# A change to a kernel

A Trainium2 kernel in Tile. Each change is traced through the code before it is run; then its result is given, and at the end why.

## The reference

~~~python
import numpy as np
import jax
import jax.numpy as jnp
def _softmax(x, axis=-1):
    return jax.nn.softmax(x, axis=axis)
def _gelu(x):
    return jax.nn.gelu(x, approximate=True)
def _silu(x):
    return jax.nn.silu(x)
def _sigmoid(x):
    return jax.nn.sigmoid(x)
def _layernorm(x, axis=-1, eps=1e-5):
    m = jnp.mean(x, axis=axis, keepdims=True)
    v = jnp.var(x, axis=axis, keepdims=True)
    return (x - m) / jnp.sqrt(v + eps)
def _scatter_add(tgt, idx, src, axis=0):
    return tgt.at[idx].add(src)
def _segment_sum(src, seg, n):
    return jax.ops.segment_sum(src, seg, n)
kernel_name = 'mk_conv_preact_d2_conv_nchw256_d268d0'
def setup_inputs(seed: int = 0):
    np.random.seed(seed)
    _w = jnp.asarray
    def _rec_inputs():
        import jax
        import jax.numpy as jnp
        _gk = jax.random.key(seed)
        x = 7.22e-05 + 1 * jax.random.normal(jax.random.fold_in(_gk, 1), (32, 256, 32, 32), jnp.float32)
        return x
    x = _rec_inputs()
    def _L0_conv_setup():
        import jax, jax.numpy as jnp
        import numpy as np
        EXP_BITS = 5
        MAN_BITS = 10
        STRIDE = 1
        PAD = 1
        def float_quantize(x, exp_bits=EXP_BITS, man=MAN_BITS):
            emax = 2 ** (exp_bits - 1) - 1
            emin = 1 - emax
            ax = jnp.abs(x)
            e = jnp.floor(jnp.log2(jnp.where(ax > 0, ax, 1.0)))
            e = jnp.clip(e, emin, emax)
            scale = jnp.exp2(e - man)
            q = jnp.round(x / scale) * scale
            maxval = (2.0 - 2.0 ** (-man)) * 2.0 ** emax
            q = jnp.clip(q, -maxval, maxval)
            return jnp.where(ax > 0, q, jnp.zeros_like(x))
        def quant_gemm(a, b):
            return float_quantize(float_quantize(a) @ float_quantize(b))
        def _unfold(x, kh, kw):
            p = jax.lax.conv_general_dilated_patches(x, (kh, kw), (STRIDE, STRIDE), [(PAD, PAD), (PAD, PAD)])
            B, CK, Ho, Wo = p.shape
            a = p.reshape(B, CK, Ho * Wo).transpose(0, 2, 1)
            return (a, Ho, Wo)
        key = jax.random.key(seed)
        k1, k2, k3 = jax.random.split(key, 3)
        B, C, H, W = (32, 256, 32, 32)
        O, K = (256, 3)
        fan_in = C * K * K
        bound = 1.0 / np.sqrt(fan_in)
        x = jax.random.normal(k1, (B, C, H, W), dtype=jnp.float32)
        weight = jax.random.uniform(k2, (O, C, K, K), dtype=jnp.float32, minval=-bound, maxval=bound)
        bias = jax.random.uniform(k3, (O,), dtype=jnp.float32, minval=-bound, maxval=bound)
        return {'x': x, 'weight': weight, 'bias': bias}
    _L0_conv_all = _L0_conv_setup()
    _L0_conv_in = {k: v for k, v in _L0_conv_all.items() if k in ('weight', 'bias', )}
    del _L0_conv_all
    def _L1_conv_setup():
        import jax, jax.numpy as jnp
        import numpy as np
        K = 7
        PAD = 3
        G = 16
        GC = 16
        BN_EPS = 1e-05
        key = jax.random.key(seed)
        ks = jax.random.split(key, 6)
        C = 256
        Cr = C // 4
        O2 = K * K * G
        x = jax.random.normal(ks[0], (4, C, 56, 56), dtype=jnp.float32)
        w1 = jax.random.normal(ks[1], (Cr, C), dtype=jnp.float32) * (1.0 / np.sqrt(C))
        bn_gamma = jnp.ones((Cr,), dtype=jnp.float32)
        bn_beta = jnp.zeros((Cr,), dtype=jnp.float32)
        bn_mean = jax.random.normal(ks[2], (Cr,), dtype=jnp.float32) * 0.1
        bn_var = jax.random.uniform(ks[3], (Cr,), dtype=jnp.float32, minval=0.5, maxval=1.5)
        w2 = jax.random.normal(ks[4], (O2, Cr), dtype=jnp.float32) * (1.0 / np.sqrt(Cr))
        b2 = jnp.zeros((O2,), dtype=jnp.float32)
        return {'x': x, 'w1': w1, 'bn_gamma': bn_gamma, 'bn_beta': bn_beta, 'bn_mean': bn_mean, 'bn_var': bn_var, 'w2': w2, 'b2': b2}
    _L1_conv_all = _L1_conv_setup()
    _L1_conv_in = {k: v for k, v in _L1_conv_all.items() if k in ('w1', 'bn_gamma', 'bn_beta', 'bn_mean', 'bn_var', 'w2', 'b2', )}
    del _L1_conv_all
    return {
        "x": x,
        "L0_conv_weight": _L0_conv_in["weight"],
        "L0_conv_bias": _L0_conv_in["bias"],
        "L1_conv_w1": _L1_conv_in["w1"],
        "L1_conv_bn_gamma": _L1_conv_in["bn_gamma"],
        "L1_conv_bn_beta": _L1_conv_in["bn_beta"],
        "L1_conv_bn_mean": _L1_conv_in["bn_mean"],
        "L1_conv_bn_var": _L1_conv_in["bn_var"],
        "L1_conv_w2": _L1_conv_in["w2"],
        "L1_conv_b2": _L1_conv_in["b2"],
    }
def reference(x, L0_conv_weight, L0_conv_bias, L1_conv_w1, L1_conv_bn_gamma, L1_conv_bn_beta, L1_conv_bn_mean, L1_conv_bn_var, L1_conv_w2, L1_conv_b2):
    import jax
    import jax.numpy as jnp
    def _L0_conv_ref(x, weight, bias):
        import jax, jax.numpy as jnp
        import numpy as np
        EXP_BITS = 5
        MAN_BITS = 10
        STRIDE = 1
        PAD = 1
        def float_quantize(x, exp_bits=EXP_BITS, man=MAN_BITS):
            emax = 2 ** (exp_bits - 1) - 1
            emin = 1 - emax
            ax = jnp.abs(x)
            e = jnp.floor(jnp.log2(jnp.where(ax > 0, ax, 1.0)))
            e = jnp.clip(e, emin, emax)
            scale = jnp.exp2(e - man)
            q = jnp.round(x / scale) * scale
            maxval = (2.0 - 2.0 ** (-man)) * 2.0 ** emax
            q = jnp.clip(q, -maxval, maxval)
            return jnp.where(ax > 0, q, jnp.zeros_like(x))
        def quant_gemm(a, b):
            return float_quantize(float_quantize(a) @ float_quantize(b))
        def _unfold(x, kh, kw):
            p = jax.lax.conv_general_dilated_patches(x, (kh, kw), (STRIDE, STRIDE), [(PAD, PAD), (PAD, PAD)])
            B, CK, Ho, Wo = p.shape
            a = p.reshape(B, CK, Ho * Wo).transpose(0, 2, 1)
            return (a, Ho, Wo)
        B = x.shape[0]
        O, C, kh, kw = weight.shape
        a, Ho, Wo = _unfold(x, kh, kw)
        a2 = a.reshape(B * Ho * Wo, C * kh * kw)
        w2 = weight.reshape(O, -1)
        out = quant_gemm(a2, w2.T) + bias[None, :]
        out = out.reshape(B, Ho * Wo, O).transpose(0, 2, 1)
        return out.reshape(B, O, Ho, Wo)
    def _L1_conv_ref(x, w1, bn_gamma, bn_beta, bn_mean, bn_var, w2, b2):
        import jax, jax.numpy as jnp
        import numpy as np
        K = 7
        PAD = 3
        G = 16
        GC = 16
        BN_EPS = 1e-05
        b, C, H, W = x.shape
        y = jnp.einsum('oc,bchw->bohw', w1, x)
        scale = bn_gamma * jax.lax.rsqrt(bn_var + BN_EPS)
        y = jax.nn.relu(y * scale[None, :, None, None] + (bn_beta - bn_mean * scale)[None, :, None, None])
        w = jnp.einsum('oc,bchw->bohw', w2, y) + b2[None, :, None, None]
        w = w.reshape(b, G, K * K, H, W)
        xp = jnp.pad(x, ((0, 0), (0, 0), (PAD, PAD), (PAD, PAD)))
        patches = jnp.stack([xp[:, :, i:i + H, j:j + W] for i in range(K) for j in range(K)], axis=2)
        patches = patches.reshape(b, G, GC, K * K, H, W)
        out = jnp.einsum('bgkhw,bgckhw->bgchw', w, patches)
        return out.reshape(b, C, H, W)
    def _gn(v, G=32, eps=1e-5):
        B_, C_, H_, W_ = v.shape
        g = v.reshape(B_, G, C_ // G, H_, W_)
        m = jnp.mean(g, axis=(2, 3, 4), keepdims=True)
        s = jnp.var(g, axis=(2, 3, 4), keepdims=True)
        return ((g - m) / jnp.sqrt(s + eps)).reshape(v.shape)
    def _ln_c(v, eps=1e-6):
        m = jnp.mean(v, axis=1, keepdims=True)
        s = jnp.var(v, axis=1, keepdims=True)
        return (v - m) / jnp.sqrt(s + eps)
    def _ln_t(v, eps=1e-5):
        m = jnp.mean(v, axis=-1, keepdims=True)
        s = jnp.var(v, axis=-1, keepdims=True)
        return (v - m) / jnp.sqrt(s + eps)
    def _to_tokens(v):
        B_, C_, H_, W_ = v.shape
        return v.reshape(B_, C_, H_ * W_).transpose(0, 2, 1)
    def _from_tokens(t, like):
        B_, C_, H_, W_ = like.shape
        return t.transpose(0, 2, 1).reshape(B_, C_, H_, W_)
    x = x + _L0_conv_ref(_gn(x), L0_conv_weight, L0_conv_bias)
    x = x + _L1_conv_ref(_gn(x), L1_conv_w1, L1_conv_bn_gamma, L1_conv_bn_beta, L1_conv_bn_mean, L1_conv_bn_var, L1_conv_w2, L1_conv_b2)
    return x
~~~

## The kernel

This version passes the check below.

~~~python
from contextlib import ExitStack
import concourse.bass as bass
import concourse.tile as tile
from concourse import mybir
from concourse.masks import make_identity
from concourse._compat import with_exitstack
F16 = mybir.dt.float16
F32 = mybir.dt.float32
AF = mybir.ActivationFunctionType
ALU = mybir.AluOpType
P = 128
B, C, H, W = 32, 256, 32, 32
N = H * W
NT = 512
RT = NT // W
CH = C // P
K0, PAD0 = 3, 1
K1, PAD1 = 7, 3
TAPS = K1 * K1
CR = 64
G = 16
GC = C // G
GN = 8
SQ = 32
GN_EPS = 1e-5
BN_EPS = 1e-5
F16_MAX = 65504.0
XR = 4
RG = 2
KP = P // RG
TR = RG * XR
SIDES = 2
JC = W // SIDES
K = H // TR
M = K * SIDES
WIN = XR + K1 - 1
WINC = JC + K1 - 1
WINI = JC + PAD1
WB = G * WIN
WPIX = K1 * WB + XR
SW = K1 * G
S = H + 2 * PAD1
T = 4
TW = P // T
PAIR = 3 * GC
PAIRS = G // 2
ROW = S * WPIX
WR = 4
NBAND = 3
SHARE = 4
NPIX = 6
RING = 24
FRONT = -56
LOAD = -63
LEAD = 18
@with_exitstack
def tile_quant_conv_then_involution(
    ctx: ExitStack,
    tc: tile.TileContext,
    x: bass.AP,
    w0: bass.AP,
    bias0: bass.AP,
    w1: bass.AP,
    bn_gamma: bass.AP,
    bn_beta: bass.AP,
    bn_mean: bass.AP,
    bn_var: bass.AP,
    w2: bass.AP,
    b2: bass.AP,
    out: bass.AP,
):
    nc = tc.nc
    PSUM = bass.MemoryType.PSUM
    const = ctx.enter_context(tc.tile_pool(name="const", bufs=1))
    xpool = ctx.enter_context(tc.tile_pool(name="xpool", bufs=5))
    small = ctx.enter_context(tc.tile_pool(name="small", bufs=2))
    work = ctx.enter_context(tc.tile_pool(name="work", bufs=2))
    dram = ctx.enter_context(tc.tile_pool(name="dram", bufs=1, space=bass.MemoryType.DRAM))
    ps_w = ctx.enter_context(tc.tile_pool(name="ps_w", bufs=1, space=PSUM))
    ps_acc = ctx.enter_context(tc.tile_pool(name="ps_acc", bufs=1, space=PSUM))
    ps_c = ctx.enter_context(tc.tile_pool(name="ps_c", bufs=1, space=PSUM))
    ps_m = ctx.enter_context(tc.tile_pool(name="ps_m", bufs=1, space=PSUM))
    def load_x(b):
        xt = xpool.tile([P, CH, N], F32, tag="x", name=f"x_{b}")
        for h in range(CH):
            nc.sync.dma_start(xt[:, h], x[b, h * P : (h + 1) * P])
        return xt
    def rsqrt(v, shape, tag):
        s = small.tile(shape, F32, tag=f"{tag}_s", name=f"{tag}_s")
        nc.scalar.activation(s, v, AF.Sqrt)
        r = small.tile(shape, F32, tag=f"{tag}_r", name=f"{tag}_r")
        nc.vector.reciprocal(r, s)
        t = small.tile(shape, F32, tag=f"{tag}_t", name=f"{tag}_t")
        nc.vector.tensor_mul(t, r, r)
        nc.vector.tensor_mul(t, t, v)
        nc.vector.tensor_scalar(t, t, -0.5, 1.5, ALU.mult, ALU.add)
        o = small.tile(shape, F32, tag=f"{tag}_o", name=f"{tag}_o")
        nc.vector.tensor_mul(o, r, t)
        return o
    x_tiles = {0: load_x(0)}
    ident = const.tile([P, P], F32, name="ident")
    make_identity(nc, ident)
    xq = const.tile([P, CH, H, W], F16, name="xq")
    eps = const.tile([P, 1], F32, name="eps")
    nc.gpsimd.memset(eps, GN_EPS)
    three_halves = const.tile([P, 1], F32, name="three_halves")
    nc.gpsimd.memset(three_halves, 1.5)
    sums_sb = [[[const.tile([P, SQ], F32, name=f"sums_{i}{l}{v}") for v in range(2)] for l in range(2)] for i in range(2)]
    for t in sum(sum(sums_sb, []), []):
        nc.gpsimd.memset(t, 0.0)
    y_sb = [const.tile([P, N // 2], F32, name=f"y_{i}") for i in range(2)]
    bands = [const.tile([P, SIDES, WINC * WB + XR], F32, name=f"band_{i}") for i in range(NBAND)]
    for t in bands[CH:]:
        nc.gpsimd.memset(t, 0.0)
    pixels = [const.tile([P, 2, PAIRS, PAIR], F32, name=f"pixels_{i}") for i in range(NPIX)]
    for t in pixels:
        nc.gpsimd.memset(t, 0.0)
    w_sb = const.tile([P, 2, RING, G, WIN], F32, name="w_sb")
    nc.vector.memset(w_sb, 0.0)
    wd = dram.tile([H, S, WPIX], F32, name="wd")
    acc = [ps_acc.tile([P, RG, NT], F32, name=f"acc_{d}") for d in range(SIDES)]
    wq = const.tile([P, CH, K0 * K0, C], F16, name="wq")
    for kh in range(CH):
        wf = bands[kh].rearrange("p d n -> p (d n)")[:, : K0 * K0 * C].rearrange("p (k c) -> p k c", c=C)
        nc.sync.dma_start(wf, w0[kh * P : (kh + 1) * P])
        nc.vector.tensor_scalar(wq[:, kh], wf, F16_MAX, -F16_MAX, ALU.min, ALU.max)
        nc.gpsimd.memset(bands[kh], 0.0)
    w2_sb = const.tile([P, K1, SW], F32, name="w2_sb")
    for i in range(2):
        nc.sync.dma_start(w2_sb[i * CR : (i + 1) * CR], w2)
    b2_sb = const.tile([P, 2, SW], F32, name="b2_sb")
    for dj in range(K1):
        t, e = divmod(dj, 2)
        nc.sync.dma_start(b2_sb[t * TW : (t + 1) * TW, e], b2[dj].partition_broadcast(TW))
    bias_sb = const.tile([P, CH], F32, name="bias_sb")
    nc.sync.dma_start(bias_sb, bias0.rearrange("(h p) -> p h", p=P))
    w1_sb = const.tile([P, CH, CR], F32, name="w1_sb")
    nc.sync.dma_start(w1_sb, w1.rearrange("(h p) o -> p h o", p=P))
    bn = const.tile([P, 4], F32, name="bn")
    for i, v in enumerate((bn_gamma, bn_beta, bn_mean, bn_var)):
        for r in range(2):
            nc.sync.dma_start(bn[r * CR : (r + 1) * CR, i : i + 1], v.unsqueeze(1))
    bn_ve = const.tile([P, 1], F32, name="bn_ve")
    nc.vector.tensor_scalar(bn_ve, bn[:, 3:4], BN_EPS, None, ALU.add)
    bn_r = rsqrt(bn_ve, [P, 1], "bn")
    bn_scale = const.tile([P, 1], F32, name="bn_scale")
    nc.vector.tensor_mul(bn_scale, bn[:, 0:1], bn_r)
    bn_shift = const.tile([P, 1], F32, name="bn_shift")
    nc.vector.tensor_mul(bn_shift, bn[:, 2:3], bn_scale)
    nc.vector.tensor_sub(bn_shift, bn[:, 1:2], bn_shift)
    for col, cols, at, n in (
        (0, S, K1 * WB, XR),
        (PAD1, PAD1, 0, PAD1 * WB),
        (W, PAD1, (K1 - PAD1) * WB, PAD1 * WB),
    ):
        to = bass.AP(
            tensor=wd.tensor,
            offset=wd.offset + col * WPIX + at,
            ap=[[ROW, H], [WPIX, cols], [1, n]],
        )
        nc.sync.dma_start(to, bands[NBAND - 1][:H, 0, :n].unsqueeze(1).to_broadcast([H, cols, n]))
    class GroupNorm:
        def __init__(self, b, layer):
            self.tiles = list(sums_sb[b % 2][layer])
        def begin(self, parts):
            self.parts = parts
            self.sums = self.tiles.pop(0)
        def add_up(self, src, part, h, n0, n1, func, bias=0.0):
            junk = work.tile([P, N], F16, tag="junk", name="junk", bufs=1)
            i = part * CH + h
            nc.scalar.activation(
                junk[:, n0:n1], src[:, h, n0:n1], func, bias=bias, accum_out=self.sums[:, i : i + 1]
            )
        def group(self):
            if self.parts == 2:
                nc.vector.tensor_add(self.sums[:, :CH], self.sums[:, :CH], self.sums[:, CH : 2 * CH])
            across = small.tile([P, SQ], F32, tag="across", name="across")
            nc.vector.transpose(across, self.sums)
            total = small.tile([P, SQ // GN], F32, tag="total", name="total")
            nc.vector.tensor_reduce(
                total, across.rearrange("p (g r) -> p g r", r=GN), mybir.AxisListType.X, ALU.add
            )
            back = small.tile([P, SQ], F32, tag="back", name="back")
            nc.vector.transpose(back, total.unsqueeze(2).to_broadcast([P, SQ // GN, GN]))
            return back[:, :CH]
        def means(self):
            self.m = small.tile([P, CH], F32, tag="mean", name="mean")
            nc.scalar.mul(self.m, self.group(), -1.0 / (GN * N))
        def squares(self, src):
            self.begin(1)
            for h in range(CH):
                self.add_up(src, 0, h, 0, N, AF.Square, self.m[:, h : h + 1])
        def variances(self):
            pv = self.group()
            self.s = small.tile([P, CH], F32, tag="s", name="s")
            nc.scalar.activation(self.s, pv, AF.Sqrt, bias=eps, scale=1.0 / (GN * N))
            self.ve = small.tile([P, CH], F32, tag="ve", name="ve")
            nc.scalar.activation(self.ve, pv, AF.Identity, bias=eps, scale=1.0 / (GN * N))
        def scales(self):
            self.r = small.tile([P, CH], F32, tag="r", name="r")
            nc.vector.reciprocal(self.r, self.s)
        def finish(self):
            t = small.tile([P, CH], F32, tag="t", name="t")
            nc.scalar.activation(t, self.r, AF.Square)
            w = small.tile([P, CH], F32, tag="w", name="w")
            for h in range(CH):
                nc.scalar.mul(w[:, h : h + 1], t[:, h : h + 1], self.ve[:, h : h + 1])
            u = small.tile([P, CH], F32, tag="u", name="u")
            nc.scalar.activation(u, w, AF.Identity, bias=three_halves, scale=-0.5)
            self.rstd = small.tile([P, CH], F32, tag="rstd", name="rstd")
            self.off = small.tile([P, CH], F32, tag="off", name="off")
            for h in range(CH):
                one = slice(h, h + 1)
                nc.scalar.mul(self.rstd[:, one], u[:, one], self.r[:, one])
                nc.scalar.mul(self.off[:, one], self.m[:, one], self.rstd[:, one])
        def apply(self, h, parts):
            one = slice(h, h + 1)
            for dst, src in parts:
                nc.scalar.activation(dst, src, AF.Identity, bias=self.off[:, one], scale=self.rstd[:, one])
    LATER = 1
    CONV = (9, 0, 9, 0)
    def front(b):
        xt = x_tiles[b]
        def stages(n):
            for _ in range(n):
                yield
        gn = GroupNorm(b, 0)
        gn.begin(1)
        for h in range(CH):
            gn.add_up(xt, 0, h, 0, N, AF.Identity)
            yield
        yield LATER
        gn.means()
        gn.squares(xt)
        yield from stages(3)
        yield LATER
        gn.variances()
        yield
        gn.scales()
        yield
        gn.finish()
        for h in range(CH):
            yield
            gn.apply(h, [(xq[:, h], xt[:, h].rearrange("p (r c) -> p r c", c=W))])
        gn = GroupNorm(b, 1)
        gn.begin(N // NT)
        units = [(nt, mh) for nt in range(N // NT) for mh in range(CH)]
        for s in range(4 * len(units) + 2):
            u, i = divmod(s, 4)
            if u < len(units):
                nt, mh = units[u]
                if i == 0:
                    pc = ps_c.tile([P, NT], F32, tag="pc", name="pc")
                for n in range(sum(CONV[:i]), sum(CONV[: i + 1])):
                    k = n if n < K0 * K0 else CH * K0 * K0 - 1 - n
                    kh, k = n // (K0 * K0), (k + K0 * K0 // 2) % (K0 * K0)
                    di, dj = k // K0 - PAD0, k % K0 - PAD0
                    r0, r1 = max(nt * RT, -di), min((nt + 1) * RT, H - di)
                    c0, c1 = max(0, -dj), min(W, W - dj)
                    nc.tensor.matmul(
                        pc.rearrange("p (r c) -> p r c", c=W)[:, r0 - nt * RT : r1 - nt * RT, c0:c1],
                        wq[:, kh, k, mh * P : (mh + 1) * P],
                        xq[:, kh, r0 + di : r1 + di, c0 + dj : c1 + dj],
                        start=n == 0,
                        stop=n == CH * K0 * K0 - 1,
                    )
            u, i = divmod(s - 3, 4)
            if 0 <= u < len(units) and i < 3:
                nt, mh = units[u]
                cols = slice(nt * NT, (nt + 1) * NT)
                if i == 0:
                    q = work.tile([P, NT], F16, tag="q", name="q", bufs=1)
                    nc.vector.tensor_scalar(q, pc, F16_MAX, -F16_MAX, ALU.min, ALU.max)
                elif i == 1:
                    nc.vector.scalar_tensor_tensor(
                        xt[:, mh, cols], q, bias_sb[:, mh : mh + 1], xt[:, mh, cols], ALU.add, ALU.add
                    )
                else:
                    gn.add_up(xt, nt, mh, nt * NT, (nt + 1) * NT, AF.Identity)
            yield
        yield LATER
        gn.means()
        gn.squares(xt)
        yield from stages(2)
        yield LATER
        gn.variances()
        yield
        gn.scales()
        yield from stages(2)
        gn.finish()
        xn = work.tile([P, CH, N], F32, tag="xn", name=f"xn_{b}", bufs=1)
        for h in range(CH):
            yield
            to = xn[:, h].rearrange("p (k d r j) -> p d k r j", d=SIDES, r=TR, j=JC)
            at = xt[:, h].rearrange("p (k r d j) -> p d k r j", d=SIDES, r=TR, j=JC)
            gn.apply(h, [(to[:, d], at[:, d]) for d in range(SIDES)])
        yield from stages(2)
        py = ps_m.tile([P, NT], F32, tag="m", name="py")
        for r0 in range(0, H, WR):
            cols = slice(r0 // 2 * W, (r0 + WR) // 2 * W)
            for kh in range(CH):
                px = xn[:, kh].rearrange("p (k d r j) -> p k r d j", d=SIDES, r=TR, j=JC)[:, r0 // TR]
                for i in range(2):
                    r = r0 % TR + 2 * i
                    nc.tensor.matmul(
                        py[i * CR : (i + 1) * CR, cols],
                        w1_sb[:, kh, :],
                        px[:, r : r + 2],
                        start=kh == 0,
                        stop=kh == CH - 1,
                    )
        nc.scalar.activation(y_sb[b % 2], py, AF.Relu, bias=bn_shift, scale=bn_scale)
        yield from stages(5)
        for m in range(0, M, 2):
            yield
            pt = ps_m.tile([P, 2, C], F32, tag="m", name="pt")
            for i in range(2):
                for h in range(CH):
                    nc.tensor.transpose(
                        pt[:, i, h * P : (h + 1) * P], xn[:, h, (m + i) * P : (m + i + 1) * P], ident
                    )
            to = pixels[(b * M + m) // 2 % NPIX].rearrange("p i a (v c) -> p (i a) v c", c=GC)
            nc.scalar.copy(to[:, :, ::2], pt.rearrange("p i (a v c) -> p (i a) v c", v=2, c=GC))
            yield
    def weights(b, r0):
        pws = [ps_w.tile([P, 2, 2, SW], F32, tag=f"pw{i}", name=f"pw{i}") for i in range(2)]
        for r in range(2):
            for t in range(T):
                for i in range(2):
                    half = slice(i * CR, (i + 1) * CR)
                    dj = slice(2 * t, min(2 * t + 2, K1))
                    nc.tensor.matmul(
                        pws[i][t * TW : (t + 1) * TW, r, : dj.stop - dj.start],
                        y_sb[b % 2][half, (r0 // 2 + r) * W : (r0 // 2 + r + 1) * W],
                        w2_sb[half, dj],
                        start=True,
                        stop=True,
                    )
        for i in range(2):
            for e in range(2):
                p = P if e == 0 else (K1 // 2) * TW
                for r, rows, d0, d1, at in ring_pieces(b, r0 + 2 * i):
                    to = w_sb[:p, e]
                    to = bass.AP(
                        tensor=to.tensor,
                        offset=to.offset + at * WB + K1 - 1 - d0,
                        ap=[to.ap[0], [WB, rows], [WB - 1, d1 - d0], [WIN, G]],
                    )
                    nc.vector.tensor_tensor(
                        to,
                        pws[i][:p, r : r + rows, e, d0 * G : d1 * G].rearrange("p r (d g) -> p r d g", g=G),
                        b2_sb[:p, e, d0 * G : d1 * G]
                        .unsqueeze(1)
                        .to_broadcast([p, rows, (d1 - d0) * G])
                        .rearrange("p r (d g) -> p r d g", g=G),
                        ALU.add,
                    )
    def ring_pieces(b, r0):
        def place(r, d):
            s = r0 + r + d - PAD1
            return (b * H + s) % RING if 0 <= s < H else None
        def together(d):
            return place(0, d) is not None and place(1, d) == place(0, d) + 1
        pieces = []
        for rows, ok in (
            ((0, 2), together),
            ((0, 1), lambda d: place(0, d) is not None and not together(d)),
            ((1, 1), lambda d: place(1, d) is not None and not together(d)),
        ):
            d = 0
            while d < K1:
                d0 = d
                while d < K1 and ok(d) and place(rows[0], d) == place(rows[0], d0) + d - d0:
                    d += 1
                if d > d0:
                    pieces.append((*rows, d0, d, place(rows[0], d0)))
                else:
                    d += 1
        return pieces
    def scatter(b, k):
        at = (b * H + k * TR) % RING
        for dj in range(K1):
            t, e = divmod(dj, 2)
            to = bass.AP(
                tensor=wd.tensor,
                offset=wd.offset + k * TR * ROW + dj * WPIX + (K1 - 1 - dj) * WB,
                ap=[[WPIX, TW], [ROW, TR], [1, WB]],
            )
            rows = w_sb[t * TW : (t + 1) * TW, e, at : at + TR]
            nc.sync.dma_start(to, rows.rearrange("p s g r -> p s (g r)"))
    def load_bands(b, k):
        band = bands[(b * K + k) % NBAND]
        for i in range(JC):
            j = i // 2 + i % 2 * JC // 2
            src = bass.AP(
                tensor=wd.tensor,
                offset=wd.offset + k * TR * ROW + (j + PAD1) * WPIX,
                ap=[[ROW - 1, TR], [JC * WPIX, SIDES], [1, WPIX]],
            )
            queue = nc.sync if i % SHARE == SHARE - 1 else nc.gpsimd
            queue.dma_start(band[j::JC, :, j * WB : j * WB + WPIX], src)
    def windows(b, m):
        k, d = divmod(m, SIDES)
        for g in range(RG):
            top = k * TR + g * XR - PAD1
            at = acc[d][:, g, : CH * WINI * WIN].rearrange("p (h j r) -> p h j r", h=CH, r=WIN)
            yield g, at, top, max(top, 0), min(top + WIN, H)
    def sums(b, m):
        k, d = divmod(m, SIDES)
        j0 = 0 if d else PAD1
        band = bands[(b * K + k) % NBAND][:, d]
        px = pixels[(b * K + k) % NPIX][:, d]
        for h in range(CH):
            for v in range(2):
                for g, at, top, f, l in windows(b, m):
                    p = slice(g * KP, (g + 1) * KP)
                    of = band[p, g * XR + j0 * WB : g * XR + (j0 + WINI) * WB]
                    of = of.rearrange("p (j g r) -> p j g r", g=G, r=WIN)
                    for t in range(T):
                        a = h * T + t
                        nc.tensor.matmul(
                            at[t * TW : (t + 1) * TW, h, :, f - top : l - top],
                            px[p, a, v * GC : v * GC + TW],
                            of[:, :, 2 * a + v, f - top : l - top],
                            start=(h, v) == (0, 0),
                            stop=(h, v) == (CH - 1, 1),
                        )
    def add_windows(b, m):
        d = m % SIDES
        to = x_tiles[b].rearrange("p h (r c) -> p h r c", c=W)
        j0 = d * (JC - PAD1)
        for g, at, top, f, l in windows(b, m):
            x_at = to[:, :, f:l, j0 : j0 + WINI]
            of = at.rearrange("p h j r -> p h r j")[:, :, f - top : l - top]
            nc.vector.tensor_tensor(x_at, of, x_at, ALU.add)
    def store(b, k):
        cols = slice(k * NT, (k + 1) * NT)
        nc.sync.dma_start(out[b].rearrange("(h p) n -> p h n", p=P)[:, :, cols], x_tiles[b][:, :, cols])
    per = 2 * M
    def due(n, lag):
        b, i = divmod(n - lag, per)
        return (b, i) if 0 <= b < B else (None, None)
    with tc.manual_schedule():
        fronts = {}
        for n in range(FRONT, B * per + 2):
            b, i = due(n, FRONT)
            if i == 0:
                fronts[b] = front(b)
            later = list(fronts)
            for part in range(2):
                for b in list(later):
                    got = next(fronts[b], fronts)
                    if got is fronts:
                        fronts.pop(b)
                    if got is not LATER:
                        later.remove(b)
            b, i = due(n, 0)
            if b is not None and i % 2 == 0:
                sums(b, i // 2)
            b, i = due(n, 1)
            if b is not None and i % 2 == 0:
                add_windows(b, i // 2)
                if i // 2 == M - 1:
                    store(b, 1)
                    x_tiles.pop(b)
            b, i = due(n, 2)
            if b is not None and i == 2 * (M - 1 - SIDES):
                store(b, 0)
            b, i = due(n, -LEAD)
            if b is not None and i % 2 == 0:
                weights(b, i // 2 * WR)
            b, i = due(n, -LEAD + 1)
            if b is not None and i % 2 == 0:
                for k in range(K):
                    if i // 2 == min((k + 1) * TR // WR, H // WR - 1):
                        scatter(b, k)
            b, i = due(n, LOAD)
            if i == 0 and b > 0:
                x_tiles[b] = load_x(b)
            b, i = due(n, 3 - 4 * NBAND)
            if b is not None and i % 4 == 0:
                load_bands(b, i // 4)
_OUT = (B, C, H, W)
def kernel(**inputs):
    import numpy as np
    import concourse.bacc as bacc
    from concourse.bass_utils import run_bass_kernel_spmd
    v = {name: np.asarray(a) for name, a in inputs.items()}
    w2 = v["L1_conv_w2"].reshape(G, K1, K1, CR).transpose(3, 2, 1, 0).reshape(CR, K1, K1 * G)
    b2 = v["L1_conv_b2"].reshape(G, K1, K1).transpose(2, 1, 0).reshape(K1, K1 * G)
    laid_out = {
        "x": v["x"].reshape(B, C, N),
        "w0": v["L0_conv_weight"].transpose(1, 2, 3, 0).reshape(C, K0 * K0, C),
        "bias0": v["L0_conv_bias"],
        "w1": v["L1_conv_w1"].T,
        "bn_gamma": v["L1_conv_bn_gamma"],
        "bn_beta": v["L1_conv_bn_beta"],
        "bn_mean": v["L1_conv_bn_mean"],
        "bn_var": v["L1_conv_bn_var"],
        "w2": w2,
        "b2": b2,
    }
    nc = bacc.Bacc("TRN2", target_bir_lowering=False, num_devices=1)
    arrays, args = {}, []
    for name, a in laid_out.items():
        a = np.ascontiguousarray(a)
        arrays[f"in_{name}"] = a
        args.append(nc.dram_tensor(f"in_{name}", a.shape, mybir.dt.from_np(a.dtype), kind="ExternalInput").ap())
    args.append(nc.dram_tensor("out_0", (B, C, N), F32, kind="ExternalOutput").ap())
    with tile.TileContext(nc) as tc:
        tile_quant_conv_then_involution(tc, *args)
    r = run_bass_kernel_spmd(nc, [arrays], core_ids=[0])
    return r.results[0]["out_0"].reshape(_OUT)
~~~

## The check

Each version is built for the chip and then run in the instruction-level simulator with its race detector on. The run must end, and the outputs must be finite and agree with the reference within bounds. A version can fail by a data race, a semaphore race, a deadlock, NaN or inf, wrong values, a read of memory that it has not written, or a refusal by the build. The simulator fills memory that was never written with NaN and refuses most reads of bytes that still belong to an earlier tile. Tile gives a tile its slot at its first write; tiles of one tag take their slots in the order in which the code first writes them, while other ready work may be reordered; a deadlock over slots is found when the kernel is built. The race detector takes semaphore waits and drains, with what follows from them, as order. Queue order serves between TensorE's matmuls and transposes, except in the row-tile case below; on another engine it does not order a compute instruction's write after an earlier compute instruction's read, whatever the distance. It also counts as data races, when nothing orders them, two engines on one PSUM bank and 32-partition quadrant, reads included; two matmuls from different row tiles of one tiling mode into one bank and quadrant; and two Pool instructions in which different Q7 cores both read or both write the same 16 partitions, the cores being counted from each operand's start partition. A wait on an engine's compute instruction covers its earlier compute instructions. Most reads of SBUF or PSUM bytes last written under another tensor's name are refused, padding included.

## Change 1, to the kernel above

~~~diff
--- before.py
+++ after.py
@@ -37,14 +37,14 @@
 WINC = JC + K1 - 1
 WINI = JC + PAD1
 WB = G * WIN
-WPIX = K1 * WB + XR
+WBP = WB + XR
+RUN = TR * WB
+SLOT = W + 1
 SW = K1 * G
-S = H + 2 * PAD1
 T = 4
 TW = P // T
 PAIR = 3 * GC
 PAIRS = G // 2
-ROW = S * WPIX
 WR = 4
 NBAND = 3
 SHARE = 4
@@ -108,8 +108,8 @@
     sums_sb = [[[const.tile([P, SQ], F32, name=f"sums_{i}{l}{v}") for v in range(2)] for l in range(2)] for i in range(2)]
     for t in sum(sum(sums_sb, []), []):
         nc.gpsimd.memset(t, 0.0)
-    y_sb = [const.tile([P, N // 2], F32, name=f"y_{i}") for i in range(2)]
-    bands = [const.tile([P, SIDES, WINC * WB + XR], F32, name=f"band_{i}") for i in range(NBAND)]
+    y_sb = const.tile([P, N // 2], F32, name="y")
+    bands = [const.tile([P, WINC, SIDES, WBP], F32, name=f"band_{i}") for i in range(NBAND)]
     for t in bands[CH:]:
         nc.gpsimd.memset(t, 0.0)
     pixels = [const.tile([P, 2, PAIRS, PAIR], F32, name=f"pixels_{i}") for i in range(NPIX)]
@@ -117,11 +117,11 @@
         nc.gpsimd.memset(t, 0.0)
     w_sb = const.tile([P, 2, RING, G, WIN], F32, name="w_sb")
     nc.vector.memset(w_sb, 0.0)
-    wd = dram.tile([H, S, WPIX], F32, name="wd")
+    wd = dram.tile([K, K1, SLOT, RUN], F32, name="wd")
     acc = [ps_acc.tile([P, RG, NT], F32, name=f"acc_{d}") for d in range(SIDES)]
     wq = const.tile([P, CH, K0 * K0, C], F16, name="wq")
     for kh in range(CH):
-        wf = bands[kh].rearrange("p d n -> p (d n)")[:, : K0 * K0 * C].rearrange("p (k c) -> p k c", c=C)
+        wf = bands[kh].rearrange("p c d n -> p (c d n)")[:, : K0 * K0 * C].rearrange("p (k c) -> p k c", c=C)
         nc.sync.dma_start(wf, w0[kh * P : (kh + 1) * P])
         nc.vector.tensor_scalar(wq[:, kh], wf, F16_MAX, -F16_MAX, ALU.min, ALU.max)
         nc.gpsimd.memset(bands[kh], 0.0)
@@ -148,17 +148,10 @@
     bn_shift = const.tile([P, 1], F32, name="bn_shift")
     nc.vector.tensor_mul(bn_shift, bn[:, 2:3], bn_scale)
     nc.vector.tensor_sub(bn_shift, bn[:, 1:2], bn_shift)
-    for col, cols, at, n in (
-        (0, S, K1 * WB, XR),
-        (PAD1, PAD1, 0, PAD1 * WB),
-        (W, PAD1, (K1 - PAD1) * WB, PAD1 * WB),
-    ):
-        to = bass.AP(
-            tensor=wd.tensor,
-            offset=wd.offset + col * WPIX + at,
-            ap=[[ROW, H], [WPIX, cols], [1, n]],
-        )
-        nc.sync.dma_start(to, bands[NBAND - 1][:H, 0, :n].unsqueeze(1).to_broadcast([H, cols, n]))
+    to = bass.AP(
+        tensor=wd.tensor, offset=wd.offset + W * RUN, ap=[[SLOT * RUN, K * K1], [RUN // TR, TR], [1, WB]]
+    )
+    nc.sync.dma_start(to, bands[NBAND - 1][: K * K1, 0].rearrange("p d n -> p (d n)")[:, :WB].unsqueeze(1).to_broadcast([K * K1, TR, WB]))
     class GroupNorm:
         def __init__(self, b, layer):
             self.tiles = list(sums_sb[b % 2][layer])
@@ -293,8 +286,8 @@
             yield
             to = xn[:, h].rearrange("p (k d r j) -> p d k r j", d=SIDES, r=TR, j=JC)
             at = xt[:, h].rearrange("p (k r d j) -> p d k r j", d=SIDES, r=TR, j=JC)
-            gn.apply(h, [(to[:, d], at[:, d]) for d in range(SIDES)])
-        yield from stages(2)
+            gn.apply(h, [(to[:, SIDES - 1 - d], at[:, d, :, :, ::-1]) for d in range(SIDES)])
+        yield from stages(3)
         py = ps_m.tile([P, NT], F32, tag="m", name="py")
         for r0 in range(0, H, WR):
             cols = slice(r0 // 2 * W, (r0 + WR) // 2 * W)
@@ -309,8 +302,8 @@
                         start=kh == 0,
                         stop=kh == CH - 1,
                     )
-        nc.scalar.activation(y_sb[b % 2], py, AF.Relu, bias=bn_shift, scale=bn_scale)
-        yield from stages(5)
+        nc.scalar.activation(y_sb, py, AF.Relu, bias=bn_shift, scale=bn_scale)
+        yield from stages(4)
         for m in range(0, M, 2):
             yield
             pt = ps_m.tile([P, 2, C], F32, tag="m", name="pt")
@@ -331,7 +324,7 @@
                     dj = slice(2 * t, min(2 * t + 2, K1))
                     nc.tensor.matmul(
                         pws[i][t * TW : (t + 1) * TW, r, : dj.stop - dj.start],
-                        y_sb[b % 2][half, (r0 // 2 + r) * W : (r0 // 2 + r + 1) * W],
+                        y_sb[half, (r0 // 2 + r) * W : (r0 // 2 + r + 1) * W],
                         w2_sb[half, dj],
                         start=True,
                         stop=True,
@@ -383,22 +376,23 @@
             t, e = divmod(dj, 2)
             to = bass.AP(
                 tensor=wd.tensor,
-                offset=wd.offset + k * TR * ROW + dj * WPIX + (K1 - 1 - dj) * WB,
-                ap=[[WPIX, TW], [ROW, TR], [1, WB]],
+                offset=wd.offset + (k * K1 + K1 - 1 - dj) * SLOT * RUN,
+                ap=[[RUN, TW], [1, RUN]],
             )
             rows = w_sb[t * TW : (t + 1) * TW, e, at : at + TR]
-            nc.sync.dma_start(to, rows.rearrange("p s g r -> p s (g r)"))
+            nc.sync.dma_start(to, rows.rearrange("p s g r -> p (s g r)"))
     def load_bands(b, k):
         band = bands[(b * K + k) % NBAND]
         for i in range(JC):
             j = i // 2 + i % 2 * JC // 2
             src = bass.AP(
                 tensor=wd.tensor,
-                offset=wd.offset + k * TR * ROW + (j + PAD1) * WPIX,
-                ap=[[ROW - 1, TR], [JC * WPIX, SIDES], [1, WPIX]],
+                offset=wd.offset + (k * K1 * SLOT + j + PAD1) * RUN,
+                ap=[[WB - 1, TR], [JC * RUN, K1 * SIDES], [1, WBP]],
             )
+            c = JC - 1 - j
             queue = nc.sync if i % SHARE == SHARE - 1 else nc.gpsimd
-            queue.dma_start(band[j::JC, :, j * WB : j * WB + WPIX], src)
+            queue.dma_start(band[j::JC, c : c + K1].rearrange("p c d n -> p (c d) n"), src)
     def windows(b, m):
         k, d = divmod(m, SIDES)
         for g in range(RG):
@@ -408,14 +402,13 @@
     def sums(b, m):
         k, d = divmod(m, SIDES)
         j0 = 0 if d else PAD1
-        band = bands[(b * K + k) % NBAND][:, d]
-        px = pixels[(b * K + k) % NPIX][:, d]
+        band = bands[(b * K + k) % NBAND][:, j0 : j0 + WINI, SIDES - 1 - d]
+        px = pixels[(b * K + k) % NPIX][:, SIDES - 1 - d]
         for h in range(CH):
             for v in range(2):
                 for g, at, top, f, l in windows(b, m):
                     p = slice(g * KP, (g + 1) * KP)
-                    of = band[p, g * XR + j0 * WB : g * XR + (j0 + WINI) * WB]
-                    of = of.rearrange("p (j g r) -> p j g r", g=G, r=WIN)
+                    of = band[p, :, g * XR : g * XR + WB].rearrange("p j (g r) -> p j g r", r=WIN)
                     for t in range(T):
                         a = h * T + t
                         nc.tensor.matmul(
~~~

### Trace

1. The diff, hunk by hunk.
- Constants: `WPIX`, `S`, `ROW` go; `WBP` = 164, `RUN` = 8·160 = 1280, `SLOT` = 33 come.
- `y_sb` becomes one buffer; bands become `[P, 22, 2, 164]`.
- `wd` becomes `[4, 7, 33, 1280]`; the `wf` view follows the new band shape.
- Three zero-fill DMAs into `wd` become one, on slot 32 of each plane.
- `apply` writes `xn` with sides swapped and columns reversed; `stages(2)` becomes 3, and `stages(5)` becomes 4.
- `weights` reads the single `y_sb`.
- `scatter` and `load_bands` address the new `wd`.
- `sums` takes band and pixels at `SIDES - 1 - d`.

2. Space. A band was 2·3524 = 7048 floats and is now 22·2·164 = 7216, so three bands grow by 3·168·4 = 2016 bytes. Dropping one `y_sb` of 512 floats returns 2048 bytes. The net is 32 bytes less per partition, and PSUM is untouched. The deleted names `S`, `WPIX` and `ROW` have no remaining use in the code.

3. Single `y_sb`: can front(b+1) overwrite it before the last `weights(b)` is issued? Tile would order accesses by issue, so an early write would give wrong values. `weights(b)` issues at ticks 16b−18 to 16b−4. For image b the previous image's last read is thus at relative tick −20, and its own first read at −18. Fronts run before weights within a tick, so the write must fall at −19 or −18.

4. Counting front's ticks from index 0 (tick −56); a `LATER` costs no tick, because part 1 resumes it.
- Indices 0 and 1: the two sums. Index 2: means and squares, then the three stages end ticks 2, 3 and 4.
- 5 variances, 6 scales, 7 finish, 8 and 9 applies. Conv step s = 0 also falls in 9, and s = 17 in 26.
- 27 means and squares, 28 stage, 29 variances, 30 scales, 31 stage, 32 finish, 33 and 34 applies.
- Three stages end 34, 35 and 36. The `py` matmuls and the Relu run at 37.

Index 37 is tick −19: after the last read at −20 and before the first at −18. The former index 36 was −20, ahead of that tick's weights, which is why two buffers had been needed. The changed `stages(3)` closes this.

5. Later stages. Four stages end 37 to 40, the loop's first yield ends 41, and the first transposes run at 42. Before, five stages ended 36 to 40, so 42 as well. `pixels` and the `pt` tiles of `ps_m` keep their times: the previous image's `pt` ends at its 48, which is 32 here, before `py` at 37. `xn` for the next image is first written at its 33, which is 49 here, after the last transpose at 48. The added waits all point to earlier-issued work, so no wait cycle arises.

6. Mirroring. `to[:, SIDES - 1 - d]` receives `at[:, d, :, :, ::-1]`, so `xn` position J = 16d'+j holds image column 31−J. Both sides are written, so all of `xn` is covered. `py` reads `(d j)` in that order, so `y` column J and the partitions of `w_sb` are output column 31−J. The reversed operand is a unit negative step from element 15 with (k r) merging at stride 32. The Trainium skill names steps of −1 among the ordinary vector conditions but says nothing specific for ScalarE or the builder; no printed line shows it refused.

7. `scatter`. Tap dj goes to plane q = 6−dj, slot O = mirrored output column. The source per partition is 8·16·10 = 1280 contiguous floats; destination `[[RUN, 32], [1, RUN]]` matches. Ring bases are 0, 8 and 16, so `at + 8` ≤ 24.

8. `load_bands`: is the diagonal right? Item n = 2q+d' reads linear slot j+3+16n = 33q + (j+3−q+16d'). Thus O = J+3−q = J−3+dj. The true relation is output = input+3−dj; with input 31−J, output is 34−J−dj, whose mirror is J−3+dj. They agree.

Window column is c+q = 15−j+q. Real output 31−O with d = 1−d' equals 16d + (15−j+q) − 3, which is window column minus 3 plus 16d, as `add_windows` needs. `sums` uses d' for band and pixels and d for `acc` and `j0`, consistently.

9. Out-of-range slots. With d'=0, j=0, q=6 the slot is −3, which lands on plane 5, slot 30: live data, not zero. Is it consumed? It is output column 34, window column 21 of side d=1; `sums` reads columns 0 to 18 there. With d'=1, j=15, q=0 the slot is 34, that is plane 1 slot 1, output −3, window column 0 of side d=0; `sums` reads 3 to 21. Neither enters a product.

10. Row shift. Row s starts at 159s. Group g reads from 4g, so row xr starts xr ≤ 3 floats before its block. Those are the previous row's group 15, positions 7 to 9. `weights` writes positions 6−d only, and `nc.vector.memset(w_sb, 0.0)` leaves 7 to 9 zero. The end is 159·7+164 = 1277 ≤ 1280, and the highest slot is 15+3+208 = 226 < 231, so nothing leaves the k block.

11. Who writes what is read? Slots 0–31 of all seven planes come from `scatter(b, k)`, slot 32 from the zero DMA (28 rows of 8·160). Scatters for k = 0..3 issue at −13, −9, −5, −3 and loads at −9, −5, −1, 3, each after its scatter; the next image's scatter k=0 is at 3, after that block's load. Unloaded band cells keep the memset zeros, since partition j always uses c = 15−j. `wf` uses 2304 of 7216 floats, then the band is cleared.

12. Operands. The load's destination `[8, 7, 2, 164]` merges (c d) at strides 328 and 164, giving `[8, 14, 164]` like the source. That is 112 runs of 656 bytes, far from any descriptor limit. The moving operand is `[64, 19, n]` with column stride 328, matching the PSUM window. Row tiles, banks and start flags keep their form.

13. Weighing. No fault was found. The riskiest new access is the single `y_sb`, safe by one tick through `yield from stages(3)`; next are the reversed slice and the diagonal, which the paired `SIDES - 1 - d` and `c = JC - 1 - j` close. The version is expected to pass.

Verdict before the run: it passes the check (chance of passing: 88 in 100).

### Result

The version passed the check. It also gave the right result on a Trainium2 chip.

## Why change 1 passed

A near version produced NaN or inf:

~~~text
NonfiniteError: wd_129 has 1312 nan elements, 7.142857142857142%
~~~

From that version to this one:

~~~diff
--- before.py
+++ after.py
@@ -149,4 +149,8 @@
     nc.vector.tensor_mul(bn_shift, bn[:, 2:3], bn_scale)
     nc.vector.tensor_sub(bn_shift, bn[:, 1:2], bn_shift)
+    to = bass.AP(
+        tensor=wd.tensor, offset=wd.offset + W * RUN, ap=[[SLOT * RUN, K * K1], [RUN // TR, TR], [1, WB]]
+    )
+    nc.sync.dma_start(to, bands[NBAND - 1][: K * K1, 0].rearrange("p d n -> p (d n)")[:, :WB].unsqueeze(1).to_broadcast([K * K1, TR, WB]))
     class GroupNorm:
         def __init__(self, b, layer):
~~~

The riskiest spot is the spare slot of `wd`. With `SLOT = W + 1`, `scatter` writes slots 0 to 31 of each plane. In `load_bands`, item 2q+d' reads slot j+3−q+16d' of plane q, counted linearly, so some reads meet a slot 32. Only the new `nc.sync.dma_start(to, bands[NBAND - 1][: K * K1, 0]...)` writes it: offset `W * RUN`, 28 planes, 8·160 = 1280 zeros each, the whole slot.

The near version lacks exactly that DMA. One load reads 8·14·164 = 18368 elements. Its message gives 1312 = 8·164 NaN, 1/14, which is 7.142857%: one of the 14 items. The message does not name the load; likely it is the first, j = 0, whose item q=4, d'=0 falls on slot 32 of plane 3. j = 1, 2, 13, 14 and 15 each meet a slot 32 once too.

The deciding rule is the stated check: memory never written holds NaN, and the message shows it reported at the read of `wd`. The values are not used: they land in window column 19 of side 1 or column 2 of side 0, while `sums` takes 0 to 18 and 3 to 21. The old layout had its own zero-fill.

The single `y_sb` holds because its write comes at tick −19, between reads at −20 and −18.

The trace in hindsight. The forecast was right. Step 11 decided the point that the near version tests: "slot 32 from the zero DMA (28 rows of 8·160)". Step 9 worked only the two extreme aliases, slots 30 and 1, and did not list the loads that meet slot 32. Recounted and agreeing: `py` at index 37, transposes at 42, loads at −9, −5, −1 and 3, highest linear slot 226 of 231, row end 1277 of 1280. Step 6 left open whether ScalarE takes the reversed operand `at[:, d, :, :, ::-1]`; the build, the simulator and the chip run settle that for this shape.

To carry over. When a DRAM scratch layout is repacked so that strided loads run across plane boundaries, list each slot the loads touch, including those whose values no matmul uses, and name the write that fills it before the first load.
